# A change to a kernel

A Trainium2 kernel in raw Bass. Each change is traced through the code before it is run; then its result is given, and at the end why.

## The inputs

From the reference program:

~~~python
kernel_name = 'mk_gnn_ffn_d1_gnn_r8_cb85c2'
~~~

The reference program's inputs, by name, type and shape:

~~~text
x: float32 [384, 1024]
src: int32 [6144]
dst: int32 [6144]
edge_type_5: int32 [6144]
L0_gnn_edge_type_weights: float32 [4]
L0_gnn_wq: float32 [1024, 1024]
L0_gnn_bq: float32 [1024]
L0_gnn_wk: float32 [1024, 1024]
L0_gnn_bk: float32 [1024]
L0_gnn_wv: float32 [1024, 1024]
L0_gnn_bv: float32 [1024]
L0_gnn_wiq: float32 [1024, 1024]
L0_gnn_biq: float32 [1024]
L0_gnn_wik: float32 [1024, 1024]
L0_gnn_bik: float32 [1024]
L0_gnn_wiv: float32 [1024, 1024]
L0_gnn_biv: float32 [1024]
L0_gnn_wo: float32 [1024, 1024]
L0_gnn_bo: float32 [1024]
L0_ffn_q_w: float32 [1024, 1024]
L0_ffn_k_w: float32 [1024, 1024]
L0_ffn_v_w: float32 [64, 1024, 128]
L0_ffn_o_w: float32 [64, 128, 1024]
L0_ffn_sel_v_w: float32 [64, 1024]
L0_ffn_sel_o_w: float32 [64, 1024]
L0_ffn_route_scale: float32 [1]
~~~

## The kernel

This version passes the check below. Parts that the changes do not touch are left out, as marked.

~~~python
import concourse.bass as bass
from concourse import mybir
from contextlib import ExitStack
P = 128
N = 384
NT = N // P
D = 1024
KT = D // P
HALF = D // 2
EDGES = 6144
CHUNKS = EDGES // P
GD = 64
PAIRS = D // P
FH = 8
FE = 8
GROUPS = 2 * FH
EPS = 1e-5
GNN_SCALE = 1.0 / 8.0
FFN_SCALE = float(P) ** -0.5
# ... lines 20 to 27 stand in the diff
LANE = 32
DIRECT = SLOTS
# ... lines 30 to 35 stand in the diff
    yield "v", 0, 1
    for h in range(FH):
        yield "q", h
        yield "k", h
# ... lines 40 to 57 left out
PLACE = {name: U_HEAD + 1 + n for n, name in enumerate(laid_out())}
UNITS = U_HEAD + 1 + len(PLACE)
R = {name: U_HEAD + n for n, name in enumerate(ring_order())}
PLACE["router",] = U_HEAD
U_ROUTER = R["router",]
assert U_HEAD % RING == 2 and U_ROUTER == U_HEAD + 1
# ... lines 64 to 69 stand in the diff
LB = 5
VF = ((2, 3, 4), (0, 1, 2))
SF = TF = (5, 6, 7)
YF = ((3, 4), (5, 6))
# ... lines 74 to 76 left out
PIECE = CHUNKS // PAIRS
# ... lines 78 to 96 left out
class Tally:
    def __init__(self, sem):
        self.sem, self.n, self.turns = sem, 0, 0
# ... lines 100 to 102 left out
    def value(self):
        return self.turns + self.n
    def enter(self, turn, per_turn):
        self.start, self.per_turn = self.n, per_turn
        self.turns = turn * per_turn
    def leave(self, turns):
        assert self.n - self.start == self.per_turn, (self.n - self.start, self.per_turn)
        self.n, self.turns = self.start + self.per_turn * turns, 0
def gnn_switch_kernel(nc, x_in, units, biases, bo, edge_type_weights, route_scale, edge_cols, src_row, dst_row, out):
# ... lines 112 to 115 left out
    with ctx:
        def sb(name, shape, dt):
            return ctx.enter_context(nc.sbuf_tensor(name, shape, dt))
        def sem(name):
            return ctx.enter_context(nc.semaphore(name))
        w_raw = sb("w_raw", [P, RING, D], fp32)
        w_hi = sb("w_hi", [P, RING, D], f32r)
        w_lo = sb("w_lo", [P, RING, D], f32r)
        hT_hi, hT_lo = sb("hT_hi", [P, KT, N], f32r), sb("hT_lo", [P, KT, N], f32r)
        large_at = (nc.sbuf_base + 31) // 32 * 32
        large = sb("large", [P, 6 * KT * N], f32r)
        late = nc.alloc_sbuf_tensor_at("late", [P, 6 * KT * N], fp32, offset=large_at)
        qT_hi, qT_lo, kT_hi, kT_lo, vT_hi, vT_lo = (
            large[:, a * KT * N:(a + 1) * KT * N].rearrange("p (k n) -> p k n", k=KT) for a in range(6))
        oT_hi, oT_lo = hT_hi, hT_lo
        o_raw = late[:, 0:FE * D].rearrange("p (e n) -> p e n", e=FE)
        copied = late[:, FE * D:(FE + COPY_BUFS) * D].rearrange("p (b n) -> p b n", b=COPY_BUFS)
        q2_hi, q2_lo = sb("q2_hi", [P, N], f32r), sb("q2_lo", [P, N], f32r)
        k2_hi, k2_lo = sb("k2_hi", [P, N], f32r), sb("k2_lo", [P, N], f32r)
        v2_hi, v2_lo = sb("v2_hi", [P, NT, P], f32r), sb("v2_lo", [P, NT, P], f32r)
        pT_hi, pT_lo = sb("pT_hi", [P, NT, N], f32r), sb("pT_lo", [P, NT, N], f32r)
# ... lines 137 to 142 stand in the diff
        spare = mask8[:, 1:3, :].rearrange("p t n -> p (t n)")
        hot_row = spare[:, 0:384].bitcast(bf16).rearrange("p (c n) -> p c n", c=6)
        hot_tile = spare[:, 384:432].bitcast(bf16).rearrange("p (c n) -> p c n", c=6)
        in_tile = spare[:, 464:512].rearrange("p (c n) -> p c n", c=6)
        chosen = spare[:, 544:640].bitcast(bf16).rearrange("p (t g) -> p t g", t=NT)
        scratch = sb("scratch", [P, 6144], fp32)
        normed = scratch[:, 3072:6144].rearrange("p (t d) -> p t d", t=NT)
        rows = scratch[:, 0:2 * PIECE * P].bitcast(int32).rearrange("p (a n) -> p a n", a=2)
        same = scratch[:, 3072:3072 + PIECE * (PIECE + 1) * P // 4].bitcast(bf16)
# ... lines 152 to 160 stand in the diff
        gated = scratch[:, 4224:4992].rearrange("p (b n) -> p b n", b=2)
        context = scratch[:, 4992:4992 + N]
        v_sum = scratch[:, 5376:5376 + N].rearrange("p (t d) -> p t d", t=NT)
        y_rows = [scratch[:, a * D:(a + 1) * D] for a in range(4)]
        slots = scratch[:, 0:SLOTS * P].rearrange("p (a d) -> p a d", a=SLOTS)
        best = scratch[:, 5760:6048].rearrange("p (a g) -> p a g", a=6)
        tile_of = scratch[:, 6048:6096]
        place_of = scratch[:, 6096:6144]
# ... lines 169 to 171 left out
        bias = sb("bias", [P, 6, KT], fp32)
        edge = sb("edge", [P, 3, CHUNKS], int32)
        key = sb("key", [P, CHUNKS], fp32)
        dup = scratch[:, 4416:4416 + CHUNKS]
# ... lines 176 to 179 left out
        weight = scratch[:, 4480:4480 + CHUNKS]
# ... lines 181 to 210 left out
        bank = [psum(f"bank{i}", 512) for i in range(3)]
# ... lines 212 to 220 left out
        hi_ready, unit_used = sem("hi_ready"), sem("unit_used")
# ... lines 222 to 230 left out
        qkv_hi_done, qkv_lo_done = sem("qkv_hi_done"), sem("qkv_lo_done")
        rows_landed, keys_made = sem("rows_landed"), sem("keys_made")
        diagonal_ready, no_edge_landed = sem("diagonal_ready"), sem("no_edge_landed")
        picks_made, cells_ready = sem("picks_made"), sem("cells_ready")
        edge_landed, edges_landed, mask_landed = sem("edge_landed"), sem("edges_landed"), sem("mask_landed")
        etw_abs_ready, etw_exp, etw_log = sem("etw_abs_ready"), sem("etw_exp"), sem("etw_log")
# ... lines 237 to 243 stand in the diff
        pair_out = sem("pair_out")
        oT_hi_done, oT_lo_done, bo_added = sem("oT_hi_done"), sem("oT_lo_done"), sem("bo_added")
        router_exp, router_back, gates_ready = sem("router_exp"), sem("router_back"), sem("gates_ready")
# ... lines 247 to 267 left out
        def out_part(table, n):
            return table[:, n // 2 * 2:n // 2 * 2 + 2, n % 2 * HALF:(n % 2 + 1) * HALF]
        def stage(i):
            if i < 3:
                return y_rows[(3, 1, 2)[i]]
            return x[:, i - 3, :] if i < 6 else y_more[:, i - 6, :]
        def turned(g):
            return bank[(7, 6)[g]][:]
        def by_halves(tile, banks_of):
            return tile.rearrange("p (b g n) -> p b g n", g=2, n=GD)[:, 0:BLOCKS, banks_of, :]
        def from_bank(b):
            return bank[b][:].rearrange("p (b n) -> p b n", n=GD)
# ... lines 280 to 288 left out
        def _(sp):
# ... lines 290 to 293 left out
            for f in range(2):
                cols = slice(f * HALF, (f + 1) * HALF)
# ... lines 296 to 305 left out
            for t, others in enumerate((slice(1, 3), slice(0, 3, 2), slice(0, 2))):
                sp.dma_start(mask_blocks[:, t, others, :],
                             no_edge.unsqueeze(1).to_broadcast([P, 2, P])).then_inc(no_edge_landed, 16)
            for s in range(RING):
                sp.wait_ge(lo_ready[s], 1)
                sp.dma_start(w_raw[:, s, :], units[RING + s]).then_inc(raw_landed[s], 16)
# ... lines 312 to 322 stand in the diff
            sp.wait_ge(zeros_ready, 1)
            sp.dma_start(sums_dram[N:2 * N, :].rearrange("(p r) d -> p (r d)", p=P).rearrange("p (c d) -> p c d", d=P),
# ... lines 325 to 331 stand in the diff
            def load_unit(*name):
                r = R[name]
                sp.wait_ge(lo_ready[r % RING], r // RING)
# ... lines 335 to 345 left out
            for u in range(U_HEAD // RING * RING, U_HEAD):
# ... lines 347 to 377 left out
            def load_sums(n):
# ... lines 379 to 381 left out
                dst = x[:, n, :] if n < NT else y_rows[n - NT]
                sp.dma_start(dst, sums_dram[n * P:(n + 1) * P, :]).then_inc(sums_landed[n % NT], 16)
# ... lines 384 to 390 left out
            for f in range(2):
                for t in range(NT):
                    sp.wait_ge(out_added, 2 * NT + NT * f + t + 1)
                    sp.dma_start(out_tiles[:, t, f * HALF:(f + 1) * HALF],
                                 x[:, t, f * HALF:(f + 1) * HALF]).then_inc(out_stored, 16)
            sp.wait_ge(out_stored, 16 * 2 * NT)
        @block.gpsimd
        def _(pool):
# ... lines 399 to 412 left out
            def make_lo(u, s):
                pool.wait_ge(hi_ready, u + 1)
                pool.tensor_tensor(w_lo[:, s, :], w_raw[:, s, :], w_hi[:, s, :].bitcast(fp32),
                                   ALU.subtract).then_inc(lo_ready[s], 1)
            def scatter(cells, values, landed):
                pool.indirect_dma_start(out=mask_dram, out_offset=bass.IndirectOffsetOnAxis(ap=cells, axis=0),
                                        in_=values, in_offset=None, bounds_check=N * N - 1,
# ... lines 420 to 432 left out
            make_lo(0, 0)
            pool.wait_ge(picks_made, 4)
            make_lo(2, 2)
            make_lo(3, 0)
# ... lines 437 to 442 left out
            for j in range(PAIRS):
                pool.wait_ge(cells_ready, j + 1)
                if j > 0:
                    pool.wait_ge(edges_landed, 16 * PIECE * j)
# ... lines 447 to 454 stand in the diff
            pool.iota(row_i[:], pattern=[[1, 1]], base=0, channel_multiplier=1).then_inc(ffn_consts, 1)
            for c in range(6):
                pool.memset(block_of[:, c:c + 1], float(c - 8)).then_inc(ffn_consts, 1)
# ... lines 458 to 464 stand in the diff
            rstds_of(1, 0, NT)
            pool.wait_ge(lo_ready[1], R["v", 0, 1] // RING + 1)
            make_lo(U_ROUTER + 1, 0)
            def lo_of(*name):
# ... lines 469 to 471 left out
                pool.tensor_tensor(w_lo[:, s, :], w_raw[:, s, :], w_hi[:, s, :].bitcast(fp32),
                                   ALU.subtract).then_inc(lo_ready[s], 1)
            def scatter_rows(h, k, t):
# ... lines 475 to 482 left out
                pool.indirect_dma_start(out=slots_dram, out_offset=bass.IndirectOffsetOnAxis(ap=slot_of[:, c:c + 1], axis=0),
                                        in_=gated_rows[:, k, t, :], in_offset=None, bounds_check=SLOT_TILES - 1,
                                        oob_is_err=False).then_inc(gated_rows_landed, 16)
            def add_rows(h, i):
# ... lines 487 to 497 left out
                pool.indirect_dma_start(out=sums_dram, out_offset=bass.IndirectOffsetOnAxis(ap=row_of[:, h, i:i + 1], axis=0),
# ... lines 499 to 531 left out
        def _(act):
# ... lines 533 to 536 left out
            for dst, src in ((etw[:], edge_type_weights.partition_broadcast(P)), (bias[:], biases),
                             (rs[:], route_scale.partition_broadcast(P))):
                act.dma_start(dst, src).then_inc(consts_landed, 16)
            def hi_at(base, step, per):
                first, turn = base
                u = first + step
                s = u % RING
                landed = 16 * (u // RING + 1)
                act.wait_ge(raw_landed[s], turn * (16 * per // RING) + landed)
                act.wait_ge(unit_used, turn * per + (u - (RING - 1)))
                act.activation(w_hi[:, s, :], w_raw[:, s, :], ACT.Copy).then_inc(hi_ready, 1)
            def hi_fixed(u, fresh=False):
                s = u % RING
                act.wait_ge(raw_landed[s], 16 * (u // RING + 1))
                if not fresh:
                    act.wait_ge(unit_used, u - (RING - 1))
                act.activation(w_hi[:, s, :], w_raw[:, s, :], ACT.Copy).then_inc(hi_ready, 1)
            def normalise(turn, t):
                act.wait_ge(shift_ready, turn * NT + t + 1)
                act.activation(normed[:, t, :], x[:, t, :], ACT.Identity, scale=rstd[:, t:t + 1],
                               bias=shift[:, t:t + 1]).then_inc(normed_ready, 1)
            def first_hT_hi(t, f):
                act.wait_ge(normed_T, 2 * t + f + 1)
                act.activation(whole_to(hT_hi, t, f), whole_from(t, f), ACT.Copy).then_inc(hT_hi_done, 1)
            def hT_his(t):
                for f in range(2):
                    n = 2 * t + f
                    act.wait_ge(normed_T, LN_STEPS + n + 1)
                    act.activation(hT_hi[:, :, t * P + f * GD:t * P + (f + 1) * GD], from_bank(LN_BANKS[n]),
                                   ACT.Copy).then_inc(hT_hi_done, 1)
# ... lines 567 to 572 left out
            hi_fixed(0, fresh=True)
# ... lines 574 to 576 left out
            hi_fixed(1, fresh=True)
# ... lines 578 to 582 left out
            act.activation(etw_abs[:], w8[:], ACT.Ln, bias=1.0).then_inc(etw_log, 1)
            hi_fixed(2, fresh=True)
            with act.Fori(0, PAIRS) as j:
                act.wait_ge(keys_made, j + 1)
                load_rows(j + 1)
                for i, dst in enumerate((qT_hi, kT_hi, vT_hi)):
                    act.wait_ge(unit_used, j * 3 + i + 1)
# ... lines 590 to 610 stand in the diff
            def exp_of(pair, head):
                act.wait_ge(max_ready, pair * 2 + head + 1)
                for t in range(NT):
# ... lines 614 to 650 stand in the diff
            hT_his(0)
            hi_fixed(U_HEAD)
            normalise(1, 1)
            hi_fixed(R["v", 0, 1])
            hT_his(1)
            hi_fixed(U_ROUTER)
            normalise(1, 2)
            hT_his(2)
            hi_fixed(R["q", 0])
            act.wait_ge(unit_used, U_ROUTER + 1)
            act.activation(route[:, 0].rearrange("p g e -> p (g e)"), bank[RF][:, 0:N], ACT.Exp,
                           scale=-1.0).then_inc(router_exp, 1)
            hi_fixed(R["k", 0])
            def f_hi_of(dst, b, done, need):
                act.wait_ge(unit_used, need)
                act.activation(dst[:], bank[b][:, 0:N], ACT.Copy).then_inc(done, 1)
            def f_exp_of(head):
                if head > 1:
                    act.wait_ge(y_landed[0], landed(head - 1))
                for t in range(NT):
                    act.wait_ge(f_max, head * NT + t + 1)
                    act.activation(F[:, t, :], bank[SF[t]][:, 0:N], ACT.Exp, bias=neg_mx[:, t:t + 1],
                                   scale=FFN_SCALE, accum_out=row_sum[:, t:t + 1]).then_inc(f_exp, 1)
            def fv_hi_of(head):
                act.wait_ge(v_gated, head * 6 + 6)
                act.activation(v2_hi[:], v_sum, ACT.Copy).then_inc(fv_hi_done, 1)
            def f_pT_hi_of(head, banks=TF):
                for g in range(2):
                    act.wait_ge(f_probs_T, head * NT + g + 1)
                    act.activation(by_halves(pT_hi[:].rearrange("p m n -> p (m n)"), g), from_bank(banks[g]),
                                   ACT.Copy).then_inc(f_pT_hi, 1)
                act.wait_ge(f_probs_T, head * NT + NT)
                act.activation(pT_hi[:, NT - 1, N - P:N], bank[banks[2]][:, 0:P], ACT.Copy).then_inc(f_pT_hi, 1)
            def context_of(head):
                act.wait_ge(f_context, head + 1)
                act.activation(context, bank[context_bank(head)][:, 0:N], ACT.Copy).then_inc(context_ready, 1)
            def hi_ring(*name):
# ... lines 688 to 690 left out
                act.wait_ge(unit_used, r - (RING - 1))
                act.activation(w_hi[:, s, :], w_raw[:, s, :], ACT.Copy).then_inc(hi_ready, 1)
# ... lines 693 to 700 left out
            def copy_out(h, m):
# ... lines 702 to 707 left out
                act.activation(copied[:, m % COPY_BUFS, :], late[:, bass.ds(copy_value[m // 2], D)],
                               ACT.Copy).then_inc(copied_act, 1)
# ... lines 710 to 713 left out
            def gcT_of(h):
                act.wait_ge(slots_T, 2 * h + 1)
                act.activation(by_halves(gcT[:].rearrange("p a n -> p (a n)"), 0),
                               turned(0).rearrange("p (b n) -> p b n", n=GD), ACT.Copy).then_inc(gcT_act, 1)
            def y_out(h, i, f):
# ... lines 719 to 725 left out
                act.activation(stage(i)[:, f * HALF:(f + 1) * HALF], bank[YF[i % 2][f]][:],
                               ACT.Copy).then_inc(y_act, 1)
            def gc_hi_of(e):
                act.wait_ge(gated_T, e + 1)
                act.activation(hT_hi[:, e, :], bank[1 + e % 2][:, 0:N], ACT.Copy).then_inc(gc_hi_done, 1)
# ... lines 731 to 788 left out
        def _(dve):
# ... lines 790 to 836 left out
            def make_lo(turn, s):
                dve.wait_ge(hi_ready, turn * RING + (s + 1))
                dve.tensor_tensor(w_lo[:, s, :], w_raw[:, s, :], w_hi[:, s, :].bitcast(fp32),
                                  ALU.subtract).then_inc(lo_ready[s], 1)
            make_lo(0, 1)
            def qkv_lo_of(j, i, dst, hi):
                dve.wait_ge(qkv_hi_done, j * 3 + i + 1)
                dve.scalar_tensor_tensor(dst[:, j, :], bank[i][:, 0:N], bias[:, i, bass.ds(j, 1)],
                                         hi[:, j, :].bitcast(fp32), ALU.add, ALU.subtract).then_inc(qkv_lo_done, 1)
# ... lines 846 to 849 left out
            def repeats(j, first, end):
                dve.wait_ge(keys_made, j + 1)
                for c in range(first, end):
                    at, wide = j * PIECE + c, (PIECE - c) * P
# ... lines 854 to 887 left out
            make_lo(1, 1)
            qkv_lo_of(0, 2, vT_lo, vT_hi)
            with dve.Fori(1, PAIRS) as j:
                step.enter(j - 1, PIECE)
                key_row(j)
                make_lo(j, 2)
                add_bo(j)
                repeats(j, 0, 2)
                qkv_lo_of(j, 0, qT_lo, qT_hi)
                repeats(j, 2, PIECE)
                cells_of(j)
                qkv_lo_of(j, 1, kT_lo, kT_hi)
                make_lo(j + 1, 1)
                qkv_lo_of(j, 2, vT_lo, vT_hi)
            step.leave(PAIRS - 1)
            make_lo(PAIRS, 2)
            def split_lo(dst, src, hi, b, done):
                if b is None:
                    dve.tensor_tensor(dst, src, hi.bitcast(fp32), ALU.subtract).then_inc(done, 1)
                else:
                    dve.scalar_tensor_tensor(dst, src, b, hi.bitcast(fp32), ALU.add, ALU.subtract).then_inc(done, 1)
            def max_of(pair, head):
                for t in range(NT):
                    c = NT * head + t
                    dve.wait_ge(scores_done, pair * 6 + 2 * t + head + 1)
# ... lines 913 to 920 left out
            def norm_of(pair, head):
                cs = slice(NT * head, NT * head + NT)
                dve.wait_ge(exp_done, pair * 6 + NT * head + NT)
                step.add(dve.reciprocal(inv_sum[:, cs], row_sum[:, cs]))
                settled()
# ... lines 926 to 963 stand in the diff
            dve.wait_ge(unit_used, U_WO + 4)
            for t in range(NT):
                add_gnn(0, t)
            dve.wait_ge(out_added, NT)
            for t in range(NT):
                layer_stats(t, 0)
            make_lo((U_WO + 7) // RING, 1)
            for t in range(NT):
                if t < NT - 1:
                    dve.wait_ge(tile_done, t + 1)
                else:
                    dve.wait_ge(unit_used, U_WO + 8)
# ... lines 976 to 979 left out
                if t == 1:
                    hT_los(0)
                    make_lo(U_HEAD // RING, U_HEAD % RING)
            for t in range(1, NT):
                hT_los(t)
                if t == 1:
                    dve.wait_ge(hi_ready, U_ROUTER + 1)
                    dve.tensor_tensor(w_lo[:, 1, :], w_raw[:, 1, :], w_hi[:, 1, :].bitcast(fp32),
# ... lines 988 to 1153 left out
            def gate_values(head, g, need):
                dve.wait_ge(unit_used, need)
# ... lines 1156 to 1208 left out
            def copy_out(h, m):
# ... lines 1210 to 1215 left out
                dve.tensor_copy(copied[:, m % COPY_BUFS, :], late[:, bass.ds(copy_value[m // 2], D)]).then_inc(copied_dve, 1)
# ... lines 1217 to 1242 left out
            def gcT_of(h):
                dve.wait_ge(slots_T, 2 * h + 2)
                dve.tensor_copy(by_halves(gcT[:].rearrange("p a n -> p (a n)"), 1),
                                turned(1).rearrange("p (b n) -> p b n", n=GD)).then_inc(gcT_dve, 1)
            def y_out(h, i):
# ... lines 1248 to 1252 left out
                dve.tensor_copy(stage(i)[:, HALF:D], bank[YF[i % 2][1]][:]).then_inc(y_dve, 1)
# ... lines 1254 to 1262 left out
            def add_out_tile(f, t, banks):
                dve.tensor_tensor(x[:, t, f * HALF:(f + 1) * HALF], bank[banks[t]][:, 0:HALF],
                                  x[:, t, f * HALF:(f + 1) * HALF], ALU.add).then_inc(out_added, 1)
            def add_out(f, need, banks):
                dve.wait_ge(unit_used, need)
# ... lines 1268 to 1336 left out
            def gc_lo_of(e):
                dve.wait_ge(gc_hi_done, e + 1)
                split_lo(hT_lo[:, e, :], bank[1 + e % 2][:, 0:N], hT_hi[:, e, :], None, gc_lo_done)
# ... lines 1340 to 1358 left out
            for t in range(NT):
                if t < NT - 1:
                    dve.wait_ge(tile_done, NT - 1 + t + 1)
                else:
                    dve.wait_ge(unit_used, R["d", 7] + 1)
                add_out_tile(1, t, OF_LAST[1])
        @block.tensor
        def _(pe):
            def three(dst, a_hi, a_lo, b_hi, b_lo, first, last):
                pe.matmul(dst, a_hi, b_hi, start=first, stop=False)
                pe.matmul(dst, a_hi, b_lo, start=False, stop=False)
                return pe.matmul(dst, a_lo, b_hi, start=False, stop=last)
# ... lines 1371 to 1383 stand in the diff
                    c = slice(kk * HALF, (kk + 1) * HALF)
                    if kk and second_half:
                        pe.wait_ge(*second_half)
                    for t in range(NT):
                        tok = slice(t * P, (t + 1) * P)
                        k = 2 * i + kk
                        if third and t == 2 and k == 0:
                            pe.wait_ge(*third)
                        last = three(bank[banks[t]][:, 0:HALF], a_hi[:, k, tok], a_lo[:, k, tok], w_hi[:, s, c],
                                     w_lo[:, s, c], k == 0, k == KT - 1)
                last.then_inc(unit_used, 1)
            def closing_row_unit(u, banks, a_hi, a_lo):
                s = unit_ready(0, u)
                for t in range(NT):
                    tok = slice(t * P, (t + 1) * P)
                    for kk in range(2):
                        c = slice(kk * HALF, (kk + 1) * HALF)
                        k = 6 + kk
                        last = three(bank[banks[t]][:, 0:HALF], a_hi[:, k, tok], a_lo[:, k, tok], w_hi[:, s, c],
                                     w_lo[:, s, c], False, k == KT - 1)
                    last.then_inc(unit_used if t == NT - 1 else tile_done, 1)
            def turn(dst, src):
                return pe.transpose(dst, src, ident[:])
            def turn_by_halves(banks, blocks, done):
                for i, block in enumerate(blocks):
                    for g in range(2):
                        rows = slice(g * GD, (g + 1) * GD)
                        last = pe.transpose(banks[g][:, i * GD:(i + 1) * GD], block[rows, :], ident[rows, rows])
                        if i == len(blocks) - 1:
# ... lines 1413 to 1416 left out
            def first_normed_turns(t):
# ... lines 1418 to 1421 left out
                for f in range(2):
                    for k in range(4):
                        last = turn(bank[FIRST_BANKS[2 * t + f]][:, k * P:(k + 1) * P],
                                    normed[:, t, (4 * f + k) * P:(4 * f + k + 1) * P])
                    last.then_inc(normed_T, 1)
            def normed_turns(t):
                pe.wait_ge(normed_ready, 1 + t + 1)
                turn_by_halves((bank[LN_BANKS[2 * t]], bank[LN_BANKS[2 * t + 1]]),
                               [normed[:, t, k * P:(k + 1) * P] for k in range(KT)], normed_T)
# ... lines 1431 to 1439 left out
            for k in range(KT):
                pe.matmul(bank[0][:, 0:N], w_hi[:, 0, k * P:(k + 1) * P], hT_hi[:, k, :], start=k == 0, stop=False)
            unit_ready(0, 0)
            for k in range(KT):
                pe.matmul(bank[0][:, 0:N], w_lo[:, 0, k * P:(k + 1) * P], hT_hi[:, k, :], start=False, stop=False)
            pe.wait_ge(hT_lo_done, LN_STEPS)
            for k in range(KT):
                last = pe.matmul(bank[0][:, 0:N], w_hi[:, 0, k * P:(k + 1) * P], hT_lo[:, k, :], start=False,
                                 stop=k == KT - 1)
            last.then_inc(unit_used, 1)
            for i in range(1, 3):
                column_unit(0, i, bank[i], hT_hi, hT_lo)
            with pe.Fori(1, PAIRS) as j:
# ... lines 1453 to 1462 stand in the diff
                            p = slice(GD * head, GD * head + GD)
                            last = pe.matmul(bank[NT * head + t][:, 0:N], a[p, tok], b[p, :], start=n == 0,
                                             stop=n == 2)
                            if n == 2:
                                last.then_inc(scores_done, 1)
            def probs_block(head, n):
                return S[:, NT * head + n % NT, n // NT * P:(n // NT + 1) * P]
            def last_probs_of(pair, head, group):
                pe.wait_ge(norm_done, pair * 6 + NT * head + NT)
                turn(bank[NT * group + 2][:, 0:P], probs_block(head, BLOCKS)).then_inc(probs_T, 1)
# ... lines 1473 to 1519 stand in the diff
            pe.wait_ge(max_ready, PAIRS * 2)
# ... lines 1521 to 1527 stand in the diff
            first_probs_of(1, 0)
            project(2)
            attend(PAIRS - 1)
            project(3, (oT_lo_done, PAIRS))
            project(4)
            for t in range(NT):
                tok = slice(t * P, (t + 1) * P)
                if t == NT - 1:
                    normed_turns(0)
                for k in range(2, KT):
                    u = U_WO + 4 + k // 2
                    s = unit_ready(0, u) if t == 0 and k % 2 == 0 else u % RING
                    c = slice(k % 2 * HALF, (k % 2 + 1) * HALF)
                    last = three(bank[WO_BANKS[1][t]][:, 0:HALF], oT_hi[:, k, tok], oT_lo[:, k, tok], w_hi[:, s, c],
                                 w_lo[:, s, c], False, k == KT - 1)
                    if t == NT - 1 and k % 2:
                        last.then_inc(unit_used, 1)
                if t < NT - 1:
                    last.then_inc(tile_done, 1)
            def first_values_of(i, t):
                r = R["v", 0, i]
                s = unit_ready(0, r)
                pe.wait_ge(hT_lo_done, LN_STEPS + 2 * t + 2)
                tok = slice(t * P, (t + 1) * P)
                for kk in range(2):
                    c = slice(kk * HALF, (kk + 1) * HALF)
                    k = 2 * i + kk
                    last = three(bank[VF[0][t]][:, 0:HALF], hT_hi[:, k, tok], hT_lo[:, k, tok], w_hi[:, s, c],
                                 w_lo[:, s, c], k == 0, False)
                if t == NT - 1:
                    last.then_inc(unit_used, 1)
# ... lines 1559 to 1566 left out
            column_unit(0, U_ROUTER, bank[RF], hT_hi, hT_lo)
# ... lines 1568 to 1576 left out
            def f_scores_of(head):
                pe.wait_ge(fq_lo_done, head + 1)
                pe.wait_ge(fk_lo_done, head + 1)
                for t in range(NT):
                    tok = slice(t * P, (t + 1) * P)
                    three(bank[SF[t]][:, 0:N], q2_hi[:, tok], q2_lo[:, tok], k2_hi[:], k2_lo[:], True,
                          True).then_inc(f_scores, 1)
            def f_probs_of(head, banks=TF):
                pe.wait_ge(f_norm, head * NT + NT)
                blocks = [F[:, n % NT, n // NT * P:(n // NT + 1) * P] for n in range(BLOCKS + 1)]
                turn_by_halves((bank[banks[0]], bank[banks[1]]), blocks[:BLOCKS], f_probs_T)
                turn(bank[banks[2]][:, 0:P], blocks[BLOCKS]).then_inc(f_probs_T, 1)
# ... lines 1589 to 1720 left out
            def dense_unit(n):
# ... lines 1722 to 1724 left out
                for kk in range(2):
                    k = 2 * i + kk
                    c = slice(kk * HALF, (kk + 1) * HALF)
                    if f == 0:
                        pe.wait_ge(gc_lo_done, k + 1)
                    for t in range(NT):
                        if n == 0 and kk == 0 and t == 1:
                            pe.wait_ge(y_act, act_rows(SLOTS * (FH - 1)))
                            pe.wait_ge(y_dve, dve_rows(SLOTS * (FH - 1)))
                        tok = slice(t * P, (t + 1) * P)
                        last = three(bank[OF_LAST[f][t]][:, 0:HALF], hT_hi[:, k, :][:, tok], hT_lo[:, k, :][:, tok],
                                     w_hi[:, s, c], w_lo[:, s, c], k == 0, k == KT - 1)
                    if kk:
                        last.then_inc(unit_used, 1)
# ... lines 1739 to 1743 left out
            s = unit_ready(0, R["d", 7])
            for t in range(NT):
                tok = slice(t * P, (t + 1) * P)
                for kk in range(2):
                    c = slice(kk * HALF, (kk + 1) * HALF)
                    last = three(bank[OF_LAST[1][t]][:, 0:HALF], hT_hi[:, 6 + kk, :][:, tok], hT_lo[:, 6 + kk, :][:, tok],
                                 w_hi[:, s, c], w_lo[:, s, c], False, kk == 1)
                last.then_inc(unit_used if t == NT - 1 else tile_done, 1)
def kernel(**inputs):
# ... lines 1753 to 1758 left out
    def column_units(w):
        o = w.shape[0] // P
        return w.reshape(o, P, KT, P).transpose(0, 3, 2, 1).reshape(o, P, D)
    def row_units(w):
        o = w.shape[1] // HALF
        return w.reshape(4, 2, P, o, HALF).transpose(3, 0, 2, 1, 4).reshape(o * 4, P, D)
    def by_turns(*lots):
        return np.stack(lots, axis=1).reshape(-1, P, D)
# ... lines 1767 to 1774 stand in the diff
    for h in range(FH):
        lots.append(row_units(v_w[h]))
        if h:
            lots.append(row_units(o_w[h - 1]))
        if h < FH - 1:
            lots += [q[h + 1:h + 2], k[h + 1:h + 2]]
    lots.append(row_units(o_w[FH - 1]))
    arrays = {
        "x": a["x"],
        "units": np.concatenate(lots),
        "biases": np.stack([g[n].reshape(KT, P).T for n in ("bq", "bk", "bv", "biq", "bik", "biv")], axis=1),
# ... lines 1786 to 1788 left out
        "edge_cols": np.stack([a[n].reshape(CHUNKS, P).T for n in ("src", "dst", "edge_type_5")], axis=1),
        "src_row": np.concatenate([a["src"], a["src"][:PIECE * P]]).reshape(PAIRS + 1, PIECE * P),
        "dst_row": np.concatenate([a["dst"], a["dst"][:PIECE * P]]).reshape(PAIRS + 1, PIECE * P),
# ... lines 1792 to 1801 left out
~~~

## The check

Each version is built for the chip and then run in the instruction-level simulator with its race detector on. The run must end, and the outputs must be finite and agree with the reference within bounds. A version can fail by a data race, a semaphore race, a deadlock, NaN or inf, wrong values, a read of memory that it has not written, or a refusal by the build. The simulator fills memory that was never written with NaN and refuses most reads of bytes that still belong to an earlier tile.

## Change 1, to the kernel above

~~~diff
--- before.py
+++ after.py
@@ -20,8 +20,9 @@
 NO_EDGE = -(2.0 ** 120)
 RING = 3
 BLOCKS = NT * NT - 1
-U_PAIR = 3 * PAIRS
-U_WO = U_PAIR + 3 * PAIRS
+U_VAL = 3 * PAIRS
+U_WO = U_VAL + 3 * PAIRS
+BEFORE_TURNS = 5
 U_HEAD = U_WO + 8
 SLOTS = 8
 SLOT_TILES = SLOTS * P
@@ -30,6 +31,10 @@
 COPIES = 15
 COPY_BUFS = 10
 EXPERTS = 24
+def value_block(i):
+    return U_VAL + i + (2 if i == 7 else 0)
+def pair_unit(pair, which):
+    return U_VAL + (8 if pair else 7) + 2 * pair + which
 def ring_order():
     yield "v", 0, 0
     yield "router",
@@ -64,6 +69,7 @@
 FIRST_BANKS = (6, 7, 3, 4, 5, 2)
 LN_BANKS = (6, 7, 3, 4, 5, 0)
 WO_BANKS = ((3, 4, 5), (0, 1, 2))
+VALUE_BANKS = ((5, 6, 7), (0, 1, 2))
 LN_STEPS = 2 * NT
 RF = 1
 RB = 6
@@ -137,6 +143,8 @@
         gcT = sb("gcT", [P, 2, HALF], fp32)
         y_more = sb("y_more", [P, 2, D], fp32)
         x = sb("x", [P, NT, D], fp32)
+        values = (y_more[:].rearrange("p a d -> p (a d)")[:, 0:NT * HALF].rearrange("p (t d) -> p t d", t=NT),
+                  late[:, 4 * KT * N:4 * KT * N + NT * HALF].rearrange("p (t d) -> p t d", t=NT))
         mask8 = sb("mask8", [P, NT, N], fp32)
         no_edge = mask8[:].rearrange("p t n -> p (t n)")[:, D:D + P]
         gates = mask8[:, 0, :].rearrange("p (t g) -> p t g", t=NT)
@@ -152,9 +160,7 @@
         later = scratch[:, 2304:2304 + PIECE * P]
         picked = scratch[:, 5424:5424 + 4 * CHUNKS].rearrange("p (k c) -> p k c", k=4)
         S = scratch[:, 0:6 * N].rearrange("p (t n) -> p t n", t=6)
-        v2T = scratch[:, 5760:5760 + N]
         pT = scratch[:, 3072:5376].rearrange("p (a m n) -> p a m n", a=2, m=NT)
-        v2 = scratch[:, 5376:5760].rearrange("p (t d) -> p t d", t=NT)
         route = scratch[:, 0:3072].rearrange("p (a g e) -> p a g e", a=8, e=FE)
         F = scratch[:, 3072:3072 + NT * N].rearrange("p (t n) -> p t n", t=NT)
         gated_rows = scratch[:, 4224:4992].rearrange("p (k t d) -> p k t d", k=2, t=NT)
@@ -237,7 +243,7 @@
         dve_step = sem("dve_step")
         q2_hi_done, q2_lo_done, k2_hi_done, k2_lo_done = (sem("q2_hi_done"), sem("q2_lo_done"), sem("k2_hi_done"),
                                                           sem("k2_lo_done"))
-        v2T_ready, v2_back, v2_done = sem("v2T_ready"), sem("v2_back"), sem("v2_done")
+        value_tile, values_done = sem("value_tile"), sem("values_done")
         scores_done, max_ready, exp_done, norm_done = (sem("scores_done"), sem("max_ready"), sem("exp_done"),
                                                        sem("norm_done"))
         probs_T, pT_done = sem("probs_T"), sem("pT_done")
@@ -312,11 +318,11 @@
             sp.wait_ge(diagonal_ready, 1)
             for t in range(NT):
                 sp.dma_start(mask_blocks[:, t, t, :], diagonal[:]).then_inc(no_edge_landed, 16)
-            with sp.Fori(2, U_PAIR // RING) as turn:
+            with sp.Fori(2, U_VAL // RING) as turn:
                 for s in range(RING):
                     sp.wait_ge(lo_ready[s], turn)
                     sp.dma_start(w_raw[:, s, :], units[turn * RING + s]).then_inc(raw_landed[s], 16)
-            with sp.Fori(U_PAIR // RING, U_PAIR // RING + 4) as turn:
+            with sp.Fori(U_VAL // RING, U_VAL // RING + 4) as turn:
                 for s in range(RING):
                     sp.wait_ge(lo_ready[s], turn)
                     sp.dma_start(w_raw[:, s, :], units[turn * RING + s]).then_inc(raw_landed[s], 16)
@@ -325,7 +331,7 @@
                          zeros[:].unsqueeze(1).to_broadcast([P, 3 * KT, P])).then_inc(zeros_landed, 16)
             sp.dma_start(slots_dram.rearrange("(a p) d -> p a d", p=P),
                          zeros[:].unsqueeze(1).to_broadcast([P, SLOTS, P])).then_inc(zeros_landed, 16)
-            with sp.Fori(U_PAIR // RING + 4, U_HEAD // RING) as turn:
+            with sp.Fori(U_VAL // RING + 4, U_HEAD // RING) as turn:
                 for s in range(RING):
                     sp.wait_ge(lo_ready[s], turn)
                     sp.dma_start(w_raw[:, s, :], units[turn * RING + s]).then_inc(raw_landed[s], 16)
@@ -447,8 +453,8 @@
                 for c in range(j * PIECE, (j + 1) * PIECE):
                     scatter(cell[:, c:c + 1], weight[:, c:c + 1], edges_landed)
                 make_lo(3 * j + 6, 0)
-            make_lo(U_PAIR + 4, 1)
-            make_lo(U_PAIR + 5, 2)
+            make_lo(U_VAL + 4, 1)
+            make_lo(U_VAL + 5, 2)
             pool.memset(ahead, 1.0).then_inc(pool_step, 1)
             pool.memset(ones, 1.0).then_inc(ffn_consts, 1)
             pool.iota(count_i[:], pattern=[[1, P]], base=0, channel_multiplier=0).then_inc(ffn_consts, 1)
@@ -458,7 +464,7 @@
             pool.wait_ge(pool_step, 6)
             pool.affine_select(out=ahead, in_=ahead, compare_op=ALU.is_gt, fill=0.0, base=0,
                                pattern=[[1, P]], channel_multiplier=-1).then_inc(ffn_consts, 1)
-            with pool.Fori(U_PAIR // RING + 2, U_HEAD // RING) as turn:
+            with pool.Fori(U_VAL // RING + 2, U_HEAD // RING) as turn:
                 for s in range(RING):
                     make_lo(turn * RING + s, s)
             make_lo(U_WO + 6, 0)
@@ -590,21 +596,18 @@
                     act.activation(dst[:, j, :], bank[i][:, 0:N], ACT.Identity,
                                    bias=bias[:, i, bass.ds(j, 1)]).then_inc(qkv_hi_done, 1)
                     hi_at((0, j), i + 3, 3)
-            def q2_hi_of(turn, b):
-                act.wait_ge(unit_used, U_PAIR + 1 + turn * 3)
-                act.activation(q2_hi[:], bank[6][:, 0:N], ACT.Identity, bias=b).then_inc(q2_hi_done, 1)
-            def k2_hi_of(turn, b, at=6):
-                act.wait_ge(unit_used, U_PAIR + 2 + turn * 3)
-                act.activation(k2_hi[:], bank[at][:, 0:N], ACT.Identity, bias=b).then_inc(k2_hi_done, 1)
-            def v2_of(pair):
-                act.wait_ge(v2_back, pair + 1)
-                act.activation(v2, bank[7][:, 0:N].rearrange("p (t d) -> p t d", t=NT), ACT.Copy).then_inc(v2_done, 1)
+            def q2_hi_of(pair):
+                act.wait_ge(unit_used, pair_unit(pair, 0) + 1)
+                act.activation(q2_hi[:], bank[6][:, 0:N], ACT.Identity, bias=bias[:, 3, pair:pair + 1]).then_inc(q2_hi_done, 1)
+            def k2_hi_of(pair):
+                act.wait_ge(unit_used, pair_unit(pair, 1) + 1)
+                act.activation(k2_hi[:], bank[7][:, 0:N], ACT.Identity, bias=bias[:, 4, pair:pair + 1]).then_inc(k2_hi_done, 1)
             def pT_of(pair, head, group=None):
                 banks = NT * (head if group is None else group)
                 alone = group is not None
                 act.wait_ge(probs_T, pair * 6 + (NT * head + 1 if alone else head + 1))
                 act.activation(pT[:, head, NT - 1, N - P:N], bank[banks + 2][:, 0:P], ACT.Copy).then_inc(pT_done, 1)
-                for g in range(2):
+                for g in range(2 if alone or head == 0 else 1):
                     act.wait_ge(probs_T, pair * 6 + (NT * head + 2 if alone else 2 * head + 3) + g)
                     act.activation(by_halves(pT[:, head].rearrange("p m n -> p (m n)"), g), from_bank(banks + g),
                                    ACT.Copy).then_inc(pT_done, 1)
@@ -614,37 +617,39 @@
                     c = NT * head + t
                     act.activation(S[:, c, :], S[:, c, :], ACT.Exp, bias=neg_mx[:, c:c + 1],
                                    accum_out=row_sum[:, c:c + 1]).then_inc(exp_done, 1)
-            def oT_hi_of(pair, at):
+            def oT_hi_of(pair):
                 act.wait_ge(pair_out, pair + 1)
-                act.activation(oT_hi[:, at, :], bank[7][:, 0:N], ACT.Copy).then_inc(oT_hi_done, 1)
-            q2_hi_of(0, bias[:, 3, 0:1])
-            hi_fixed(U_PAIR + 3)
-            k2_hi_of(0, bias[:, 4, 0:1], 0)
-            hi_fixed(U_PAIR + 4)
+                act.activation(oT_hi[:, pair, :], bank[6][:, 0:N], ACT.Identity,
+                               bias=bias[:, 5, pair:pair + 1]).then_inc(oT_hi_done, 1)
+            hi_fixed(U_VAL + 3)
+            hi_fixed(U_VAL + 4)
             act.wait_ge(bo_added, PAIRS)
             act.wait_ge(edges_landed, 16 * CHUNKS)
             act.dma_start(mask8[:], mask_dram.rearrange("(t p n) k -> p t (n k)", t=NT, p=P)).then_inc(mask_landed, 16)
+            for u in range(U_VAL + 5, pair_unit(1, 0)):
+                hi_fixed(u)
+            q2_hi_of(0)
+            hi_fixed(pair_unit(1, 0))
+            k2_hi_of(0)
+            hi_fixed(pair_unit(1, 1))
             exp_of(0, 0)
             exp_of(0, 1)
-            with act.Fori(1, PAIRS) as j:
-                hi_at((U_PAIR, j), 2, 3)
-                q2_hi_of(j, bias[:, 3, bass.ds(j, 1)])
-                v2_of(j - 1)
+            for j in range(1, PAIRS):
+                q2_hi_of(j)
+                hi_fixed(pair_unit(j, 0) + 2)
+                hi_fixed(pair_unit(j, 1) + 2)
                 pT_of(j - 1, 0)
-                hi_at((U_PAIR, j), 3, 3)
                 pT_of(j - 1, 1)
-                k2_hi_of(j, bias[:, 4, bass.ds(j, 1)])
-                hi_at((U_PAIR, j), 4, 3)
-                oT_hi_of(j - 1, j - 1)
+                k2_hi_of(j)
+                oT_hi_of(j - 1)
                 exp_of(j, 0)
                 exp_of(j, 1)
             hi_fixed(U_WO + 2)
             pT_of(PAIRS - 1, 0, 0)
-            v2_of(PAIRS - 1)
             hi_fixed(U_WO + 3)
             pT_of(PAIRS - 1, 1, 0)
             hi_fixed(U_WO + 4)
-            oT_hi_of(PAIRS - 1, PAIRS - 1)
+            oT_hi_of(PAIRS - 1)
             for u in range(U_WO + 5, U_HEAD):
                 hi_fixed(u)
             normalise(1, 0)
@@ -926,38 +931,48 @@
                 for c in range(NT * head, NT * head + NT):
                     dve.tensor_scalar(S[:, c, :], S[:, c, :], inv_sum[:, c:c + 1], None,
                                       ALU.mult).then_inc(norm_done, 1)
-            def v2T_of(pair, b):
-                dve.wait_ge(unit_used, pair * 3 + (U_PAIR + 3))
-                dve.tensor_scalar(v2T, bank[7][:, 0:N], b, None, ALU.add).then_inc(v2T_ready, 1)
+            def values_of(g, t):
+                if t < NT - 1:
+                    dve.wait_ge(value_tile, (NT - 1) * g + t + 1)
+                else:
+                    dve.wait_ge(unit_used, value_block(4 * g + 3) + 1)
+                dve.tensor_copy(values[g][:, t, :], bank[VALUE_BANKS[g][t]][:, 0:HALF]).then_inc(values_done, 1)
+            def last_pT_of(pair):
+                dve.wait_ge(probs_T, pair * 6 + 6)
+                dve.tensor_copy(by_halves(pT[:, 1].rearrange("p m n -> p (m n)"), 1),
+                                from_bank(NT + 1)).then_inc(pT_done, 1)
             def q2_lo_of(pair, b):
                 dve.wait_ge(q2_hi_done, pair + 1)
                 split_lo(q2_lo[:], bank[6][:, 0:N], q2_hi[:], b, q2_lo_done)
-            def k2_lo_of(pair, b, at=6):
+            def k2_lo_of(pair, b):
                 dve.wait_ge(k2_hi_done, pair + 1)
-                split_lo(k2_lo[:], bank[at][:, 0:N], k2_hi[:], b, k2_lo_done)
-            def oT_lo_of(pair, at):
+                split_lo(k2_lo[:], bank[7][:, 0:N], k2_hi[:], b, k2_lo_done)
+            def oT_lo_of(pair, at, b):
                 dve.wait_ge(oT_hi_done, pair + 1)
-                split_lo(oT_lo[:, at, :], bank[7][:, 0:N], oT_hi[:, at, :], None, oT_lo_done)
+                split_lo(oT_lo[:, at, :], bank[6][:, 0:N], oT_hi[:, at, :], b, oT_lo_done)
             dve.wait_ge(rows_landed, 32 * (PAIRS + 1))
+            for t in range(NT):
+                values_of(0, t)
             q2_lo_of(0, bias[:, 3, 0:1])
-            k2_lo_of(0, bias[:, 4, 0:1], 0)
+            k2_lo_of(0, bias[:, 4, 0:1])
+            for t in range(NT):
+                values_of(1, t)
             max_of(0, 0)
             max_of(0, 1)
-            v2T_of(0, bias[:, 5, 0:1])
             norm_of(0, 0)
             norm_of(0, 1)
             with dve.Fori(1, PAIRS) as j:
                 step.enter(j - 1, 14)
                 q2_lo_of(j, bias[:, 3, bass.ds(j, 1)])
+                last_pT_of(j - 1)
                 k2_lo_of(j, bias[:, 4, bass.ds(j, 1)])
-                oT_lo_of(j - 1, j - 1)
+                oT_lo_of(j - 1, j - 1, bias[:, 5, bass.ds(j - 1, 1)])
                 max_of(j, 0)
                 max_of(j, 1)
                 norm_of(j, 0)
                 norm_of(j, 1)
-                v2T_of(j, bias[:, 5, bass.ds(j, 1)])
             step.leave(PAIRS - 1)
-            oT_lo_of(PAIRS - 1, PAIRS - 1)
+            oT_lo_of(PAIRS - 1, PAIRS - 1, bias[:, 5, PAIRS - 1:PAIRS])
             def add_gnn(f, t):
                 dve.tensor_tensor(x[:, t, f * HALF:(f + 1) * HALF], bank[WO_BANKS[f][t]][:, 0:HALF],
                                   x[:, t, f * HALF:(f + 1) * HALF], ALU.add).then_inc(out_added, 1)
@@ -1371,13 +1386,14 @@
             def unit_ready(turns, u):
                 pe.wait_ge(lo_ready[u % RING], turns + (u // RING + 1))
                 return u % RING
-            def column_unit(turns, u, dst, b_hi, b_lo):
-                s = unit_ready(turns, u)
-                for k in range(KT):
+            def column_unit(turns, u, dst, b_hi, b_lo, blocks=range(KT)):
+                s = unit_ready(turns, u) if blocks[0] == 0 else u % RING
+                for k in blocks:
                     c = slice(k * P, (k + 1) * P)
                     last = three(dst[:, 0:N], w_hi[:, s, c], w_lo[:, s, c], b_hi[:, k, :], b_lo[:, k, :], k == 0,
                                  k == KT - 1)
-                last.then_inc(unit_used, 1)
+                if blocks[-1] == KT - 1:
+                    last.then_inc(unit_used, 1)
             def row_unit(turns, u, banks, a_hi, a_lo, i, third=None, second_half=None):
                 s = unit_ready(turns, u)
                 for kk in range(2):
@@ -1453,10 +1469,12 @@
                 for i in range(3):
                     pe.wait_ge(qkv_lo_done, j * 3 + (i - 2))
                     column_unit(j, i, bank[i], hT_hi, hT_lo)
-            def scores_of(pair):
+            def scores_of(pair, emptied=None):
                 pe.wait_ge(q2_lo_done, pair + 1)
                 pe.wait_ge(k2_lo_done, pair + 1)
                 for t in range(NT):
+                    if emptied:
+                        pe.wait_ge(emptied, NT + t + 1)
                     tok = slice(t * P, (t + 1) * P)
                     for n, (a, b) in enumerate(((q2_hi, k2_hi), (q2_hi, k2_lo), (q2_lo, k2_hi))):
                         for head in range(2):
@@ -1473,47 +1491,51 @@
             def first_probs_of(head, group):
                 turn_by_halves((bank[NT * group], bank[NT * group + 1]), [probs_block(head, n) for n in range(BLOCKS)],
                                probs_T)
-            def values_back(pair):
-                pe.wait_ge(v2T_ready, pair + 1)
-                for t in range(NT):
-                    last = turn(bank[7][:, t * P:(t + 1) * P], v2T[:, t * P:(t + 1) * P])
-                last.then_inc(v2_back, 1)
             def attend(pair):
-                pe.wait_ge(v2_done, pair + 1)
+                pe.wait_ge(values_done, NT * (pair // 4 + 1))
                 pe.wait_ge(pT_done, pair * 6 + 6)
+                if pair:
+                    pe.wait_ge(oT_lo_done, pair)
+                pe.wait_ge(q2_lo_done, min(pair + 2, PAIRS))
                 for m in range(NT):
                     for head in range(2):
-                        p = slice(GD * head, GD * head + GD)
-                        last = pe.matmul(bank[7][p, 0:N], v2[:, m, p], pT[:, head, m, :], start=m == 0,
-                                         stop=m == NT - 1)
+                        d = pair % 4 * P + GD * head
+                        last = pe.matmul(bank[6][GD * head:GD * head + GD, 0:N], values[pair // 4][:, m, d:d + GD],
+                                         pT[:, head, m, :], start=m == 0, stop=m == NT - 1)
                 last.then_inc(pair_out, 1)
-            pe.wait_ge(qkv_lo_done, PAIRS * 3 - 2)
-            column_unit(0, U_PAIR, bank[6], qT_hi, qT_lo)
-            pe.wait_ge(qkv_lo_done, PAIRS * 3 - 1)
-            column_unit(0, U_PAIR + 1, bank[0], kT_hi, kT_lo)
-            pe.wait_ge(qkv_lo_done, PAIRS * 3)
-            s = unit_ready(0, U_PAIR + 2)
-            for k in range(KT):
-                c = slice(k * P, (k + 1) * P)
-                last = three(bank[7][:, 0:N], w_hi[:, s, c], w_lo[:, s, c], vT_hi[:, k, :], vT_lo[:, k, :], k == 0,
-                             k == KT - 1)
-                if k == 2:
-                    scores_of(0)
-            last.then_inc(unit_used, 1)
-            with pe.Fori(1, PAIRS) as j:
-                pe.wait_ge(k2_lo_done, j)
-                column_unit(j, U_PAIR, bank[6], qT_hi, qT_lo)
-                values_back(j - 1)
+            def value_rows(i):
+                u, banks = value_block(i), VALUE_BANKS[i // 4]
+                s = unit_ready(0, u)
+                for kk in range(2):
+                    c = slice(kk * HALF, (kk + 1) * HALF)
+                    k = i % 4 * 2 + kk
+                    if i < 4:
+                        pe.wait_ge(qkv_lo_done, 3 * k + 3)
+                    for t in range(NT):
+                        tok = slice(t * P, (t + 1) * P)
+                        last = three(bank[banks[t]][:, 0:HALF], vT_hi[:, k, tok], vT_lo[:, k, tok], w_hi[:, s, c],
+                                     w_lo[:, s, c], k == 0, k == KT - 1)
+                        if k == KT - 1 and t < NT - 1:
+                            last.then_inc(value_tile, 1)
+                last.then_inc(unit_used, 1)
+            for i in range(7):
+                value_rows(i)
+            column_unit(0, pair_unit(0, 0), bank[6], qT_hi, qT_lo)
+            column_unit(0, pair_unit(0, 1), bank[7], kT_hi, kT_lo)
+            value_rows(7)
+            scores_of(0, values_done)
+            for j in range(1, PAIRS):
+                if j > 1:
+                    pe.wait_ge(oT_lo_done, j - 1)
+                column_unit(0, pair_unit(j, 0), bank[6], qT_hi, qT_lo)
+                column_unit(0, pair_unit(j, 1), bank[7], kT_hi, kT_lo, range(BEFORE_TURNS))
                 last_probs_of(j - 1, 0, 0)
                 last_probs_of(j - 1, 1, 1)
                 first_probs_of(0, 0)
                 first_probs_of(1, 1)
-                pe.wait_ge(q2_lo_done, j + 1)
-                column_unit(j, U_PAIR + 1, bank[6], kT_hi, kT_lo)
+                column_unit(0, pair_unit(j, 1), bank[7], kT_hi, kT_lo, range(BEFORE_TURNS, KT))
                 attend(j - 1)
                 scores_of(j)
-                pe.wait_ge(oT_lo_done, j)
-                column_unit(j, U_PAIR + 2, bank[7], vT_hi, vT_lo)
             def project(n, second_half=None):
                 row_unit(0, U_WO + n, WO_BANKS[n // 4], oT_hi, oT_lo, n % 4,
                          second_half=second_half)
@@ -1521,7 +1543,6 @@
             project(0)
             last_probs_of(PAIRS - 1, 0, 0)
             first_probs_of(0, 0)
-            values_back(PAIRS - 1)
             project(1)
             pe.wait_ge(pT_done, PAIRS * 6 - NT)
             last_probs_of(PAIRS - 1, 1, 0)
@@ -1767,8 +1788,10 @@
     q, k = column_units(f["q_w"]), column_units(f["k_w"])
     v_w = f["v_w"].reshape(FH, FE, D, P).transpose(0, 2, 1, 3).reshape(FH, D, FE * P)
     o_w = f["o_w"].reshape(FH, FE * P, D)
+    value_rows = row_units(g["wiv"].T)
+    pair_columns = by_turns(*(column_units(g[n]) for n in ("wiq", "wik")))
     lots = [by_turns(*(column_units(g[n]) for n in ("wq", "wk", "wv"))),
-            by_turns(*(column_units(g[n]) for n in ("wiq", "wik", "wiv"))),
+            value_rows[:7], pair_columns[:2], value_rows[7:], pair_columns[2:],
             row_units(g["wo"].T),
             column_units(np.concatenate([f["sel_v_w"], f["sel_o_w"]]))]
     lots += [q[:1], k[:1]]
~~~

### Trace

1. Hunks in order.
 - Constants: `U_PAIR` becomes `U_VAL` = 24, with `U_WO` = 48, `U_HEAD` = 56 and `BEFORE_TURNS` = 5.
 - `value_block`, `pair_unit`: new unit numbering. `VALUE_BANKS` = ((5,6,7),(0,1,2)).
 - `values`: two [P,3,512] fp32 views, one in `y_more`, one in `late` from column 12288. Views `v2T`, `v2` go.
 - Semaphores: `value_tile`, `values_done` replace `v2T_ready`, `v2_back`, `v2_done`.
 - SP and Pool: names only, same numbers.
 - ACT: q2 from bank 6, k2 from bank 7, oT from bank 6 with bias 5. `pT_of` drops one copy for head 1, and the pair loop is unrolled.
 - DVE: `values_of` and `last_pT_of` are new; `v2T_of` goes.
 - PE: split `column_unit`, `value_rows`, new `attend`, `scores_of(…, emptied)`, new order.
 - Host: unit order.

2. Unit numbering. `value_block(0..6)` = 24..30 and `value_block(7)` = 33. `pair_unit(0,·)` = 31, 32; `pair_unit(1,·)` = 34, 35; `pair_unit(7,·)` = 46, 47. The host lots are `value_rows[:7]` (24..30), `pair_columns[:2]` (31, 32), `value_rows[7:]` (33), `pair_columns[2:]` (34..47). `row_units` gives 2*4 = 8 units and `by_turns` gives 16, total 24. They match, and PE consumes 24, 25, ..., 47 in that order.

3. Does every unit get one hi and one lo? ACT: `hi_at` covers up to 26, then 27, 28, then `range(29, 34)`, then 34, 35. Loop j=1 gives 36, 37; j=4 gives 42, 43; j=7 gives 48, 49. Then come 50, 51, 52 and 53..55. Lo: Pool makes 24 and 27 through `3 * j + 6`, DVE 25 and 26, Pool 28, 29, then turns 10..17 = 30..53, then 54; DVE makes 55. Continuous.

4. Does the arithmetic survive? `value_rows(i)` multiplies `vT[:, k, tok]` with k = i%4*2+kk by rows k of wiv.T and columns of half i//4, giving tokens by 512 features. `attend` takes `d = pair % 4 * P + GD * head`. The bias moves behind the attention. `norm_of` multiplies S rows by `inv_sum`, so each row sums to one and adding bias 5 to the context equals adding it to the values. Output partition GD*head+i is feature i of that head in the pair, matching `bias[:, 5, pair]`. Closed.

5. Does `values[1]` overwrite vT_hi while it is read? The view is columns 0..1535 of vT_hi's 3072, so k = 0..3. `values_of(1, 0)` waits `value_tile` >= 3, raised in `value_rows(7)` at k = 7. What PE still reads for t = 1, 2 is k = 7, columns 2688..3071. Blocks 0..3 were read by units 28 and 29, earlier on PE, and the Trainium skill's tensor-engine page says matmuls complete in program order. Closed. `values[0]` needs 1536 of the 2048 elements of `y_more`; its printed uses are FFN staging, though whether an omitted view lies in it is not visible.

6. First use of the value banks. `value_rows(0)` opens banks 5, 6, 7. Group 1 opens banks 0, 1, 2 after PE has passed `qkv_lo_done` >= 3*7+3 = 24, so the last qkv reads of banks 0..2 are over. Closed.

7. When are banks 5, 6, 7 emptied? `value_rows(3)` (unit 27) at k = 7 raises `value_tile` to 1 and 2, and `unit_used` to 28. DVE then runs `dve.tensor_copy(values[g][:, t, :], bank[VALUE_BANKS[g][t]][:, 0:HALF])`: t=0 reads bank 5, t=1 bank 6, t=2 bank 7, raising `values_done` to 1, 2, 3. Bank 5 is next written by `scores_of(0, values_done)`, which waits for at least NT+1 = 4, so it is covered.

8. Bank 6 is next written by `column_unit(0, pair_unit(0, 0), bank[6], qT_hi, qT_lo)`, and bank 7 by the column unit after it. What does PE wait for before these? `column_unit` holds only `unit_ready(0, 31)`: `lo_ready[1]` >= 11. `value_rows(4..6)` wait only for `lo_ready` too, since the `qkv_lo_done` wait is under `if i < 4`. No `values_done` wait comes before `scores_of(0, values_done)`, which is after both column units.

9. Could an indirect chain order the copies first? Lo of unit 31 comes from Pool's turn 10, s=1, which waits `hi_ready` >= 32. ACT's hi 31 waits `raw_landed[1]` and `unit_used` >= 29, which PE alone raises. Ahead of it ACT also waits for `bo_added` >= 8 and `edges_landed` >= 768; those rest on DVE's `add_bo` and `cells_of` from before `values_of`. Pool between its pair loop and turn 10 waits `pool_step` and `hi_ready` only. SP's load of unit 31 waits `lo_ready[1]` >= 10, Pool's unit 28. DVE itself makes no lo between 26 and 55. So no printed path leads from `values_of(0, 1)` or `values_of(0, 2)` to PE's units 31 and 32.

10. Does the distance in time close it? Units 28, 29, 30 lie between, each 18 large matmuls, so the copies usually finish first. But DVE also stands at `dve.wait_ge(rows_landed, …)` and behind its own queue, and elapsed time is not an order. The PSUM page of the Trainium skill asks for a semaphore guard by bank × quadrant; here a TensorE write with start set and a VectorE read share bank 6 (then 7) on all quadrants with none.

11. Remaining places: j = 1, PE writes bank 6 after `scores_of(0)` waited `q2_lo_done` >= 1; for j > 1, `oT_lo_done` >= j-1 guards it. Bank 7 is guarded by `k2_lo_done` in `scores_of`. `attend(j-1)` waits `q2_lo_done` >= j+1 before taking bank 6. Split `column_unit` keeps bank 7 open while turns go to banks 0..5. Closed.

12. `pT_done`: a pair adds 3 for head 0, 2 from ACT and 1 from DVE for head 1, total 6, and `attend` waits the full total. Pair 7 is all ACT, and the wait for 45 comes after `attend(6)` had 42. `probs_T` +6 is the head 1, g=1 transpose that DVE waits for. Closed.

13. Deadlock? j=1: ACT's hi 36 needs `unit_used` >= 34 and hi 37 needs 35, both reached before PE needs unit 36. ACT order q2, pT, k2, oT follows PE order; DVE order q2_lo, last_pT, k2_lo, oT_lo does too. No cycle.

14. Weighing: numbering, arithmetic, counts and progress hold. The one fault is the missing order between DVE's reads of banks 6 and 7 and the PE writes of units 31 and 32. It exists on every schedule as an unordered pair, even where values come out right. The forecast is a data race report on PSUM bank 6.

Verdict before the run: it fails with a data race (chance of passing: 10 in 100).

### Result

The version failed with a data race.

~~~text
PsumBankConflict: PSUM bank conflict (core 0): PE WRITE(bank6) and the earlier DVE READ(bank6) both use PSUM bank 6, partitions 0-31, and nothing orders them: the earlier instruction is DVE instruction #147 and engine PE is only synchronized with DVE instructions through #145.
Prior Instruction I-3078 : DVE TensorCopy wait:S[value_tile]>=2 out=[dt.float32@y_more_set+512:[[2048, 128], [1, 512]]] in=[dt.float32@bank6_set:[[512, 128], [1, 512]]]  update:S[values_done]++1
Current Instruction I-5150 :  PE Matmult wait:S[lo_ready1]>=11 out=[dt.float32@bank6_set:[[512, 128], [1, 384]]] in=[dt.float32r@large_set:[[18432, 128], [1, 384]], dt.float32r@w_hi_set+1024:[[3072, 128], [1, 128]]] start_tensor_calc=True stop_tensor_calc=False tile_size=(128, 128) tile_position=(0, 0) 
  Fi
~~~

## Trying a fix

Step 8 found this: I-3078 is `values_of(0, 1)` reading bank 6, I-5150 opens unit 31 (`lo_ready1` >= 11) on it, without a `values_done` wait. Bank 7 has the same slip before unit 32. PE needs counts 2 and 3 there, already raised by DVE.

~~~diff
--- before.py
+++ after.py
@@ -1521,5 +1521,7 @@
             for i in range(7):
                 value_rows(i)
+            pe.wait_ge(values_done, NT - 1)
             column_unit(0, pair_unit(0, 0), bank[6], qT_hi, qT_lo)
+            pe.wait_ge(values_done, NT)
             column_unit(0, pair_unit(0, 1), bank[7], kT_hi, kT_lo)
             value_rows(7)
~~~

DVE raises `values_done` to 2 after reading bank 6 and to 3 after bank 7, so each column unit now starts after its bank was emptied. Those copies need only `value_tile` >= 2 and `unit_used` >= 28, which PE raised at unit 27, so no cycle appears. The remaining risk is a second fault the first one hid, such as an omitted view inside `y_more` or an omitted use of a bank; a pass is likely. Chance of passing: 82 in 100.

The patched version passed the check.

The run confirms the order: 2 copies precede unit 31 and all 3 precede unit 32. The patched version was not run on a chip. The patch cures the fault. The message names bank 6 alone; the bank 7 wait rests on the code and was not tested alone. The forecast's "need only" is false: DVE also stands at `dve.wait_ge(rows_landed, 32 * (PAIRS + 1))` first, a count of 288.

## Why change 1 failed

The rule that decides the case is in the Trainium skill's PSUM page: two engines on one bank and quadrant must be ordered. By that page, if copy and matmul use the bank at once, a chip raises a collision error and the read mostly gets wrong data; by the code, a later copy would read overwritten values. Before the change, `values_of` did not exist, so banks 6 and 7 held no such unread values here.

The trace in hindsight. The trace's forecast was right. Step 8 decided it by listing the waits before units 31 and 32 and finding `values_done` in none of them; step 9 followed the lo, hi and load chain and found no path to the copies. Recounted: unit 31 is slot 1, turn 10, so the wait is 11; its hi needs `unit_used` >= 29; 18 matmuls per value unit is 2*3*3. Step 9's words on `add_bo` and `cells_of`, step 5's on `y_more` and step 12's on the `probs_T` increments lean partly on left-out lines. For step 9 the message settles the doubt, since it shows PE synchronized with DVE only through #145. The patched version, which adds two waits on `values_done`, settles the doubts on steps 5 and 12 and the deadlock question of step 13, for the simulator only.

To carry over. When a change gives a PSUM bank a new user, look, for each bank and quadrant, for a wait, direct or through a chain, that orders the uses of two engines, here the copy that empties the bank before the next matmul there; a wait for weights gives that order only if its chain shows that copy complete.
